# A change to a kernel

A Trainium2 kernel in raw Bass. Each change is traced through the code before it is run; then its result is given, and at the end why.

## The inputs

From the reference program:

~~~python
kernel_name = 'mk_cond_resid_d4_seqx_r4_03d825'
~~~

The reference program's inputs, by name, type and shape:

~~~text
x: float32 [64, 64, 512]
itok_B_1_198: int32 [64]
itok_B_0_7: int32 [64]
itok_B_0_6: int32 [64]
itok_B_0_3: int32 [64]
L0_cond_weights: float32 [200, 64, 64]
L1_cond_weights: float32 [8, 64, 64]
L2_cond_W: float32 [512, 512]
L2_cond_A: float32 [8, 16, 512]
L2_cond_Bm: float32 [8, 512, 16]
L2_cond_scalings: float32 [8]
L3_cond_W_base: float32 [512, 512]
L3_cond_Wt: float32 [512, 512]
L3_cond_A: float32 [4, 16, 512]
L3_cond_B_w: float32 [4, 512, 16]
L3_cond_Wp: float32 [512, 512]
L3_cond_scaling: float32 [4]
~~~

## The kernel

This version passes the check below.

~~~python
from contextlib import ExitStack
import concourse.bass as bass
from concourse import mybir
F32 = mybir.dt.float32
F32R = mybir.dt.float32r
I32 = mybir.dt.int32
ALU = mybir.AluOpType
ACT = mybir.ActivationFunctionType
ET = mybir.EngineType
NP = 32
KC = 4
NX = 4
NS = 4
NTA = 4
NV = 8
NM = 4
NY = 4
NO = 3
NU = 2
WARM = 5
QB = 4
NQ = NP // QB
VL = 4
CL_POOL = (0, 3)
A3T, B2T, B3T, A2T = 0, 256, 768, 1024
WA_COLS = 1536
ID, MB, MK, SC2, SC3, I2 = 0, 128, 130, 134, 135, 136
CC_COLS = 200
VROWS = 576
RG = 4
def build(nc, xT, wa, cc, w2, wbt, wt, wpt, w0t, w1, ivec, ireg, out):
    vd = nc.dram_tensor("v_table", (2 * VROWS, 512), F32).ap()
    vdh, vdl = vd[0:VROWS], vd[VROWS:2 * VROWS]
    with ExitStack() as ctx:
        def sb(name, shape, dt=F32):
            return ctx.enter_context(nc.sbuf_tensor(name, shape, dt))
        def sem(name):
            return ctx.enter_context(nc.semaphore(name))
        X = sb("X", [128, NX, 2, KC, 128])
        XS = sb("XS", [128, NS, KC, 256], F32R)
        FH = sb("FH", [128, KC, 512], F32R)
        FL = sb("FL", [128, KC, 512], F32R)
        TA2 = sb("TA2", [128, 8, 8, 16], F32R)
        TE = sb("TE", [128, 4, 8, 16], F32R)
        TAP = sb("TAP", [128, NTA, 8, 64], F32R)
        VP = sb("VP", [128, NV, 512], F32R)
        G3S = VP[:, :, :].rearrange("p (k h) n -> p k h n", h=2)
        BD0 = sb("BD0", [128, 2 * QB, 128])
        BD1 = sb("BD1", [128, 2 * QB, 128])
        W1I = sb("W1I", [128, 8, 64])
        MS = sb("MS", [128, NM, 2, 128], F32R)
        YS = sb("YS", [128, NY, 2, 512], F32R)
        W2S = YS
        OUT = sb("OUT", [128, NO, 2, 512])
        WPT = OUT[:, 0:2, :, :].rearrange("p a b n -> p (a b) n")
        B2S = sb("B2S", [128, KC, 2, 128], F32R)
        B3S = sb("B3S", [128, KC, 2, 64], F32R)
        A3S = sb("A3S", [128, KC, 2, 64], F32R)
        CU = sb("CU", [128, NU, 256])
        DU = sb("DU", [128, NU, 256])
        UU = sb("UU", [128, NU, 128])
        US = sb("US", [128, NU, 2, 128], F32R)
        WA = sb("WA", [128, WA_COLS])
        CC = sb("CC", [128, CC_COLS])
        W2 = sb("W2", [128, KC, 512])
        G3 = sb("G3", [128, KC, 512])
        WT = sb("WT", [128, KC, 512])
        T = WT
        W1R = sb("W1R", [128, 8, 64])
        PT = sb("PT", [128, KC, 2, 64])
        PTS = sb("PTS", [128, KC, 2, 64], F32R)
        HB = sb("HB", [128, 128], F32R)
        BPM = sb("BPM", [128, 4, 128], F32R)
        T3 = sb("T3", [128, 2, 512])
        BC = T3[:, 0, :]
        V3T = sb("V3T", [128, 2, 512], F32R)
        V2U = sb("V2U", [128, 512])
        PST = V2U
        WPS = sb("WPS", [128, KC, 2, 512], F32R)
        VTS = WPS
        IV = sb("IV", [128, 65], I32)
        IX = sb("IX", [128, 32], I32)
        IR = sb("IR", [1, 256], I32)
        bank = {n: ctx.enter_context(nc.psum_tensor(n, [128, 512], F32))
                for n in ("Y0", "Y1", "Y2", "Z0", "Z1", "U0", "U1", "M")}
        FB = [bank[n] for n in ("Y0", "Y1", "Z0", "Z1")]
        V2B, PB, V3B, BPB, PSB = bank["Y2"], bank["U0"], bank["U1"], bank["M"], bank["M"]
        CB = [bank[n] for n in ("U0", "U1", "M", "Y2")]
        BASEB, BTB = bank["U0"], bank["U1"]
        LASTB = [bank[f"Y{(NP - 3) % 3}"], bank[f"Y{(NP - 2) % 3}"]]
        def yb(i):
            return bank[f"Y{i % 3}"]
        def zb(i):
            return bank[f"Z{i % 2}"]
        def ub(i):
            return bank[f"U{i % 2}"]
        def f32(ap):
            return ap.bitcast(F32)
        def wa_k(at, n, k):
            return WA[:, at + n * k:at + n * (k + 1)]
        def ta2(h):
            return TA2[:, :, :, :].rearrange("p a (k h) r -> p h k a r", h=2)[:, h]
        def te(h):
            return TE[:, :, :, :].rearrange("p e (k h) r -> p h k e r", h=2)[:, h]
        def columns(h):
            return slice(256 * h, 256 * h + 256)
        sc2, sc3 = CC[:, SC2:SC2 + 1], CC[:, SC3:SC3 + 1]
        a2v = WA[:, A2T:A2T + 512].rearrange("p (k a r) -> p k a r", k=KC, a=8)
        b2v = WA[:, B2T:B2T + 512].rearrange("p (k n) -> p k n", k=KC)
        a3v = WA[:, A3T:A3T + 256].rearrange("p (k n) -> p k n", k=KC)
        b3v = WA[:, B3T:B3T + 256].rearrange("p (k n) -> p k n", k=KC)
        ptb = PB[:, 0:256].rearrange("p (k n) -> p k n", k=KC)
        btb = BTB[:, 0:256].rearrange("p (k e r) -> p k e r", k=KC, e=4)
        dma_ir, dma_iv, dma_cc, dma_wa, dma_a2t, dma_w1, dma_vt = (
            sem(f"dma_{n}") for n in ("ir", "iv", "cc", "wa", "a2t", "w1", "vt"))
        dma_w2 = [sem(f"dma_w2_{k}") for k in range(KC)]
        dma_wbt = [sem(f"dma_wbt_{k}") for k in range(KC)]
        dma_wt = [sem(f"dma_wt_{k}") for k in range(KC)]
        dma_wpt = [sem(f"dma_wpt_{k}") for k in range(KC)]
        dma_x = [sem(f"dma_x{s}") for s in range(NX)]
        dma_out = [sem(f"dma_out{s}") for s in range(NO)]
        dma_v = [sem(f"dma_v{s}") for s in range(NV)]
        dma_bd = [sem(f"dma_bd{s}") for s in range(2)]
        pe_warm, pe_ps, pe_p, pe_v3, pe_bp, pe_v2, pe_c, pe_base, pe_f, pe_bt = (
            sem(f"pe_{n}") for n in ("warm", "ps", "p", "v3", "bp", "v2", "c", "base", "f", "bt"))
        pe_m, pe_lr1, pe_main, pe_lr2, pe_left, pe_last = (
            sem(f"pe_{n}") for n in ("m", "lr1", "main", "lr2", "left", "last"))
        act_w2h, act_g3h, act_b2h, act_b3h, act_a3h, act_wth, act_pst, act_wph, act_pt, act_v3x, act_bph, act_v3h = (
            sem(f"act_{n}") for n in ("w2h", "g3h", "b2h", "b3h", "a3h", "wth", "pst", "wph", "pt", "v3x", "bph", "v3h"))
        act_a2h, act_v2u, act_ch, act_bc, act_fh, act_bth = (
            sem(f"act_{n}") for n in ("a2h", "v2u", "ch", "bc", "fh", "bth"))
        act_xh, act_mh, act_cu, act_uh, act_yh, act_out, act_last = (
            sem(f"act_{n}") for n in ("xh", "mh", "cu", "uh", "yh", "out", "last"))
        dve_zero, dve_g2, dve_g3, dve_g3h, dve_w2l, dve_g3l, dve_b2l, dve_b3l, dve_ix = (
            sem(f"dve_{n}") for n in ("zero", "g2", "g3", "g3h", "w2l", "g3l", "b2l", "b3l", "ix"))
        dve_wpl, dve_ptl, dve_v3a, dve_bpl, dve_bpm, dve_v3l, dve_a2l, dve_t, dve_cl = (
            sem(f"dve_{n}") for n in ("wpl", "ptl", "v3a", "bpl", "bpm", "v3l", "a2l", "t", "cl"))
        dve_fl, dve_btl, dve_w1i, dve_a3l, dve_wtl = (sem(f"dve_{n}") for n in ("fl", "btl", "w1i", "a3l", "wtl"))
        dve_xl, dve_tap, dve_ml, dve_du, dve_uu, dve_ul, dve_yl, dve_out = (
            sem(f"dve_{n}") for n in ("xl", "tap", "ml", "du", "uu", "ul", "yl", "out"))
        pool_zero, pool_cl, pool_bd = (sem(f"pool_{n}") for n in ("zero", "cl", "bd"))
        def wait_cl(eng, e):
            if e in CL_POOL:
                eng.wait_ge(pool_cl, CL_POOL.index(e) + 1)
            else:
                eng.wait_ge(dve_cl, e + 1 - sum(j < e for j in CL_POOL))
        def wait_out_slot(eng, g):
            if g >= NO:
                eng.wait_ge(dma_out[g % NO], 16 * (g // NO))
        I0R, I1R, IAR, IER = 0, 64, 128, 192
        def table_rows(eng_t, off, count, most):
            return nc.values_load_multi_w_load_instructions(
                IR[0:1, off:off + count], engines=[eng_t], min_val=0, max_val=most,
                skip_runtime_bounds_check_because="rows of the adapter tables, by the reference")[1]
        block = ctx.enter_context(nc.Block())
        @block.sync
        def _(sp):
            def load_x(g):
                if g >= NX:
                    sp.wait_ge(dve_xl, 2 * (g - NX) + 2)
                sp.dma_start(X[:, g % NX, :, :, :], xT[g]).then_inc(dma_x[g % NX], 16)
            def load_w2(k):
                sp.dma_start(W2[:, k, :], w2[:, k, :]).then_inc(dma_w2[k], 16)
            def load_g3(k):
                sp.dma_start(G3[:, k, :], wbt[:, k, :]).then_inc(dma_wbt[k], 16)
            sp.dma_start(CC[:, :], cc).then_inc(dma_cc, 16)
            load_w2(0)
            load_w2(1)
            load_g3(1)
            sp.dma_start(WA[:, 0:A2T], wa[:, 0:A2T]).then_inc(dma_wa, 16)
            for k in range(KC):
                sp.dma_start(WT[:, k, :], wt[:, k, :]).then_inc(dma_wt[k], 16)
            for k in range(KC):
                sp.dma_start(WPT[:, k, :], wpt[:, k, :]).then_inc(dma_wpt[k], 16)
            rows = {}
            def load_rows(q):
                a = table_rows(ET.SP, I0R + 2 * QB * q, 2 * QB, 199)
                b = table_rows(ET.SP, I1R + 2 * QB * q, 2 * QB, 7)
                for j in range(2 * QB):
                    rows[2 * QB * q + j] = (a[j], b[j])
            def load_w0(i):
                if i >= 2 * QB:
                    sp.wait_ge(pe_m, i - 2 * QB + 1)
                for b in range(2):
                    h = slice(64 * b, 64 * b + 64)
                    sp.dma_start(BD0[h, i % (2 * QB), h],
                                 w0t[bass.DynSlice(rows[2 * i + b][0], 1), :, :].rearrange("o r n -> (o r) n")
                                 ).then_inc(dma_bd[(i // QB) % 2], 16)
            def load_w1(i):
                for b in range(2):
                    h = slice(64 * b, 64 * b + 64)
                    sp.dma_start(BD1[h, i % (2 * QB), h],
                                 W1I[h, bass.DynSlice(rows[2 * i + b][1], 1), :].rearrange("p o n -> p (o n)")
                                 ).then_inc(dma_bd[(i // QB) % 2], 16)
            for k in range(2, KC):
                load_g3(k)
                load_w2(k)
            for h in range(2):
                sp.dma_start(W1R[64 * h:64 * h + 64, :, :], w1).then_inc(dma_w1, 16)
            load_x(0)
            sp.dma_start(WA[:, A2T:WA_COLS], wa[:, A2T:WA_COLS]).then_inc(dma_a2t, 16)
            load_x(1)
            sp.wait_ge(dma_ir, 16)
            sp.wait_ge(pool_zero, 1)
            load_rows(0)
            for i in range(QB):
                load_w0(i)
            sp.wait_ge(dve_w1i, 1)
            for i in range(QB):
                load_w1(i)
            sp.wait_ge(dve_v3l, 1)
            sp.dma_start(vd.rearrange("(h r) n -> r h n", h=2)[512:576], f32(V3T[0:64, :, :])).then_inc(dma_vt, 16)
            for e in range(4):
                sp.wait_ge(act_ch, e + 1)
                sp.dma_start(vdh[128 * e:128 * e + 128], f32(VTS[:, e, 0, :])).then_inc(dma_vt, 16)
            for e in (0, 1, 2, 3):
                wait_cl(sp, e)
                sp.dma_start(vdl[128 * e:128 * e + 128], f32(VTS[:, e, 1, :])).then_inc(dma_vt, 16)
            for g in range(2, NX):
                load_x(g)
            load_rows(1)
            for i in range(QB, 2 * QB):
                load_w0(i)
                load_w1(i)
            for g in range(NP // 2 - 2):
                if g + NX < NP // 2:
                    load_x(g + NX)
                if g + QB < NP // 2:
                    if g % 2 == 0:
                        load_rows(g // 2 + 2)
                    for i in (2 * g + 2 * QB, 2 * g + 2 * QB + 1):
                        load_w0(i)
                        load_w1(i)
                sp.wait_ge(act_out, 2 * g + 2)
                sp.dma_start(out[256 * g:256 * g + 256, :].rearrange("(j p) n -> p j n", p=128),
                             OUT[:, g % NO, :, :]).then_inc(dma_out[g % NO], 16)
            for i in range(NP - 4, NP - 2):
                sp.wait_ge(act_out, i + 1)
                sp.dma_start(out[128 * i:128 * i + 128, :], OUT[:, (i // 2) % NO, i % 2, :]
                             ).then_inc(dma_out[(i // 2) % NO], 16)
            i, slot = NP - 2, (NP // 2 - 1) % NO
            sp.wait_ge(dve_out, 1)
            sp.dma_start(out[128 * i:128 * i + 128, :], OUT[:, slot, 0, :]).then_inc(dma_out[slot], 16)
            i = NP - 1
            sp.wait_ge(act_last, 1)
            sp.dma_start(out[128 * i:128 * i + 128, columns(0)], OUT[:, slot, 1, columns(0)]
                         ).then_inc(dma_out[slot], 16)
            for s in range(NO):
                parts = [2 if g == NP // 2 - 2 else 3 if g == NP // 2 - 1 else 1 for g in range(s, NP // 2, NO)]
                sp.wait_ge(dma_out[s], 16 * sum(parts))
        @block.tensor
        def _(pe):
            pe.wait_ge(dve_zero, 1)
            z = UU[:, :, :].rearrange("p a n -> p (a n)")
            for n in range(WARM):
                pe.matmul(V2B[:, 0:256], UU[:, 0, :], z, start=True, stop=True)
            pe.matmul(V2B[:, 0:128], UU[:, 0, :], z[:, 0:128], start=True, stop=True).then_inc(pe_warm, 1)
            def f_terms(k, l, r, c):
                return pe.matmul(FB[c][:, :], W2S[:, k, l, 128 * c:128 * c + 128], G3S[:, k, r, :],
                                 start=(k + l + r == 0), stop=(k == KC - 1 and r == 1))
            def f_high(k):
                if k == 0:
                    pe.wait_ge(dve_g3h, 1)
                else:
                    pe.wait_ge(act_g3h, k)
                    pe.wait_ge(act_w2h, k + 2)
                for c in (1, 2, 3, 0):
                    if k == 0 and c < 2:
                        pe.wait_ge(act_w2h, 2 - c)
                    f_terms(k, 0, 0, c)
            def f_low2(k):
                pe.wait_ge(dve_w2l, k + 1)
                for c in range(KC):
                    f_terms(k, 1, 0, c)
            def f_low3(k):
                pe.wait_ge(dve_g3l, k + 1)
                for c in range(KC):
                    f_terms(k, 0, 1, c)
            def v2(k):
                pe.wait_ge(dve_g3l, k + 1)
                for l, r in ((0, 0), (0, 1), (1, 0)):
                    last = pe.matmul(V2B[:, :], B2S[:, k, l, :], G3S[:, k, r, :],
                                     start=(k + l + r == 0), stop=(k == KC - 1 and l == 1))
                return last
            f_high(0)
            f_low3(0)
            f_low2(0)
            f_high(1)
            f_low2(1)
            f_low3(1)
            pe.wait_ge(dve_b2l, 1)
            pe.wait_ge(pe_warm, 1)
            v2(0)
            v2(1)
            pe.wait_ge(dve_a3l, 1)
            for k in range(KC):
                pe.wait_ge(dve_wtl, k + 1)
                for r, half in enumerate((FH, FL)):
                    last = pe.matmul(PSB[:, :], A3S[:, k, :, :].rearrange("p h n -> p (h n)"), half[:, k, :],
                                     start=(k + r == 0), stop=(k + r == KC))
            last.then_inc(pe_ps, 1)
            pe.wait_ge(dve_b3l, 1)
            for k in range(KC):
                pe.wait_ge(dve_wpl, k + 1)
                for r in range(2):
                    last = pe.matmul(V3B[:, :], B3S[:, k, :, :].rearrange("p h n -> p (h n)"), WPS[:, k, r, :],
                                     start=(k + r == 0), stop=(k + r == KC))
            last.then_inc(pe_v3, 1)
            pe.wait_ge(act_pst, 1)
            pe.wait_ge(dma_cc, 16)
            for c in range(KC):
                last = pe.matmul(ptb[:, c, :], PST[:, 128 * c:128 * c + 128], CC[:, I2:I2 + 64],
                                 start=True, stop=True)
            last.then_inc(pe_p, 1)
            f_high(2)
            f_low2(2)
            f_low3(2)
            pe.wait_ge(act_pt, 2)
            pe.wait_ge(dma_wa, 16)
            for k in range(KC):
                last = pe.matmul(BPB[:, 0:128], PT[:, k, :, :].rearrange("p o n -> p (o n)"), wa_k(B2T, 128, k),
                                 start=(k == 0), stop=(k == KC - 1))
            last.then_inc(pe_bp, 1)
            v2(2)
            v2(3).then_inc(pe_v2, 1)
            pe.wait_ge(dve_bpm, 1)
            pe.wait_ge(dve_v3l, 1)
            for e in range(4):
                if e == 3:
                    pe.wait_ge(act_v2u, 1)
                pe.matmul(CB[e][:, :], BPM[:, e, :], V3T[:, 0, :], start=True, stop=False)
                pe.matmul(CB[e][:, :], BPM[:, e, :], V3T[:, 1, :], start=False, stop=True).then_inc(pe_c, 1)
            pe.wait_ge(dve_ptl, 1)
            pe.wait_ge(dve_w2l, KC)
            pe.wait_ge(dve_t, 1)
            for k in range(KC):
                for r in range(2):
                    last = pe.matmul(BASEB[:, :], PTS[:, k, :, :].rearrange("p h n -> p (h n)"), W2S[:, k, r, :],
                                     start=(k + r == 0), stop=(k + r == KC))
            last.then_inc(pe_base, 1)
            for c in range(KC):
                f_terms(KC - 1, 0, 0, c)
                f_terms(KC - 1, 1, 0, c)
                f_terms(KC - 1, 0, 1, c).then_inc(pe_f, 1)
            pe.wait_ge(act_bc, 1)
            pe.wait_ge(dve_t, 2)
            for c in range(KC):
                last = pe.matmul(BTB[:, 64 * c:64 * c + 64], BC[:, 128 * c:128 * c + 128], CC[:, I2:I2 + 64],
                                 start=True, stop=True)
            last.then_inc(pe_bt, 1)
            def main(i):
                pe.wait_ge(dve_xl, i + 1)
                if i == 2:
                    pe.wait_ge(dve_t, 4)
                elif i >= 3:
                    pe.wait_ge(dve_yl, i - 2)
                for k in range(KC):
                    if i == 0:
                        pe.wait_ge(dve_fl, k + 1)
                    hi, lo = XS[:, i % NS, k, 0:128], XS[:, i % NS, k, 128:256]
                    pe.matmul(yb(i)[:, :], hi, FH[:, k, :], start=(k == 0), stop=False)
                    pe.matmul(yb(i)[:, :], hi, FL[:, k, :], start=False, stop=False)
                    last = pe.matmul(yb(i)[:, :], lo, FH[:, k, :], start=False, stop=False)
                last.then_inc(pe_main, 1)
            def m(j):
                pe.wait_ge(pool_bd, 2 * j // QB + 1)
                if j == 0:
                    pe.wait_ge(dve_t, 3)
                else:
                    pe.wait_ge(dve_ml, j)
                for b in range(2):
                    s = (2 * j + b) % (2 * QB)
                    pe.matmul(bank["M"][:, 128 * b:128 * b + 128], BD0[:, s, :], BD1[:, s, :],
                              start=True, stop=True).then_inc(pe_m, 1)
            def lr1(i):
                pe.wait_ge(dve_xl, i + 1)
                pe.wait_ge(dve_tap, i + 1)
                if i >= 2:
                    pe.wait_ge(dve_du, i - 1)
                for k in range(KC):
                    last = pe.matmul(ub(i)[:, 0:256],
                                     TAP[:, i % NTA, 2 * k:2 * k + 2, :].rearrange("p h n -> p (h n)"),
                                     XS[:, i % NS, k, :], start=(k == 0), stop=(k == KC - 1))
                last.then_inc(pe_lr1, 1)
            def lr2(i):
                pe.wait_ge(dve_ul, i + 1)
                pe.wait_ge(dma_v[i % NV], 16 * (i // NV + 1))
                pe.matmul(yb(i)[:, :], US[:, i % NU, 0, :], VP[:, i % NV, :], start=False, stop=False)
                pe.matmul(yb(i)[:, :], US[:, i % NU, 1, :], VP[:, i % NV, :], start=False, stop=True
                          ).then_inc(pe_lr2, 1)
            def left_terms(o, i, c):
                mh, ml = MS[:, i % NM, 0, :], MS[:, i % NM, 1, :]
                pe.matmul(o, mh, YS[:, i % NY, 0, c], start=True, stop=False)
                pe.matmul(o, mh, YS[:, i % NY, 1, c], start=False, stop=False)
                return pe.matmul(o, ml, YS[:, i % NY, 0, c], start=False, stop=True)
            def left(i):
                pe.wait_ge(dve_yl, i + 1)
                pe.wait_ge(dve_ml, i // 2 + 1)
                if i >= 2:
                    pe.wait_ge(act_out, i - 1)
                left_terms(zb(i)[:, :], i, slice(0, 512)).then_inc(pe_left, 1)
            main(0)
            m(0)
            main(1)
            lr1(0)
            lr1(1)
            main(2)
            lr2(0)
            lr1(2)
            lr2(1)
            lr1(3)
            m(1)
            for i in range(3, NP - 1):
                main(i)
                lr2(i - 1)
                lr1(i + 1)
                if i % 2 and i > 3:
                    m(i // 2)
                left(i - 3)
            lr2(NP - 2)
            m(NP // 2 - 1)
            left(NP - 4)
            main(NP - 1)
            lr2(NP - 1)
            left(NP - 3)
            left(NP - 2)
            pe.wait_ge(dve_yl, NP)
            for h in range(2):
                left_terms(LASTB[h][:, 0:256], NP - 1, columns(h)).then_inc(pe_last, 1)
        @block.scalar
        def _(act):
            def copy(out_, in_):
                return act.activation(out_, in_, ACT.Copy)
            def xh(i):
                g = i // 2
                act.wait_ge(dma_x[g % NX], 16 * (g // NX + 1))
                if i >= NS:
                    act.wait_ge(pe_main, i - NS + 1)
                    act.wait_ge(pe_lr1, i - NS + 1)
                copy(XS[:, i % NS, :, 0:128], X[:, g % NX, i % 2, :, :]).then_inc(act_xh, 1)
            def cu(i):
                act.wait_ge(pe_lr1, i + 1)
                if i >= NU:
                    act.wait_ge(dve_du, i - NU + 1)
                copy(CU[0:64, i % NU, :], ub(i)[64:128, 0:256])
                copy(CU[64:128, i % NU, :], ub(i)[0:64, 0:256]).then_inc(act_cu, 1)
            def uh(i):
                act.wait_ge(dve_uu, i + 1)
                if i >= NU:
                    act.wait_ge(pe_lr2, i - NU + 1)
                for b in range(2):
                    c = slice(64 * b, 64 * b + 64)
                    last = act.activation(US[:, i % NU, 0, c], UU[:, i % NU, c], ACT.Copy,
                                          scale=CC[:, MB + b:MB + b + 1])
                last.then_inc(act_uh, 1)
            def mh(j):
                act.wait_ge(pe_m, 2 * j + 2)
                if 2 * j >= NM:
                    act.wait_ge(pe_left, 2 * j - NM + 2)
                s = 2 * j % NM
                copy(MS[:, s:s + 2, 0, :], bank["M"][:, 0:256].rearrange("p (b n) -> p b n", b=2)).then_inc(act_mh, 1)
            def yh(i):
                act.wait_ge(pe_lr2, i + 1)
                if i >= NY:
                    act.wait_ge(pe_left, i - NY + 1)
                copy(YS[:, i % NY, 0, :], yb(i)[:, :]).then_inc(act_yh, 1)
            def out_copy(i):
                act.wait_ge(pe_left, i + 1)
                wait_out_slot(act, i // 2)
                copy(OUT[:, (i // 2) % NO, i % 2, :], zb(i)[:, :]).then_inc(act_out, 1)
            def w2h(k):
                act.wait_ge(dve_g2, k + 1)
                copy(W2S[:, k, 0, :], W2[:, k, :]).then_inc(act_w2h, 1)
            def g3h(k):
                act.wait_ge(dve_g3, k + 1)
                copy(G3S[:, k, 0, :], G3[:, k, :]).then_inc(act_g3h, 1)
            def ch(e):
                act.wait_ge(dve_t, e + 1)
                copy(VTS[:, e, 0, :], T[:, e, :]).then_inc(act_ch, 1)
            def fh(c):
                act.wait_ge(pe_f, c + 1)
                copy(FH[:, c, :], FB[c][:, :]).then_inc(act_fh, 1)
            act.dma_start(G3[:, 0, :], wbt[:, 0, :]).then_inc(dma_wbt[0], 16)
            act.wait_ge(dma_w2[0], 16)
            copy(W2S[:, 0, 0, 128:512], W2[:, 0, 128:512]).then_inc(act_w2h, 1)
            act.wait_ge(dve_g2, 1)
            copy(W2S[:, 0, 0, 0:128], W2[:, 0, 0:128]).then_inc(act_w2h, 1)
            w2h(1)
            g3h(1)
            act.wait_ge(dma_wa, 16)
            copy(B2S[:, :, 0, :], b2v).then_inc(act_b2h, 1)
            copy(A3S[:, :, 0, :], a3v).then_inc(act_a3h, 1)
            copy(B3S[:, :, 0, :], b3v).then_inc(act_b3h, 1)
            for k in range(KC):
                act.wait_ge(dma_wt[k], 16)
                copy(FH[:, k, :], WT[:, k, :]).then_inc(act_wth, 1)
            for k in range(KC):
                act.wait_ge(dma_wpt[k], 16)
                copy(WPS[:, k, 0, :], WPT[:, k, :]).then_inc(act_wph, 1)
            act.wait_ge(pe_ps, 1)
            copy(PST[:, :], PSB[:, :]).then_inc(act_pst, 1)
            g3h(2)
            w2h(2)
            act.wait_ge(pe_v3, 1)
            copy(T3[0:64, 0, :], V3B[64:128, :])
            copy(T3[64:128, 0, :], V3B[0:64, :]).then_inc(act_v3x, 1)
            act.wait_ge(pe_p, 1)
            copy(PTS[:, :, 0, :], ptb).then_inc(act_pt, 1)
            copy(PT[:, :, :, :], ptb.rearrange("p k (o n) -> p k o n", o=1).broadcast_to([128, KC, 2, 64])
                 ).then_inc(act_pt, 1)
            g3h(3)
            act.wait_ge(dma_cc, 16)
            act.wait_ge(dve_v3a, 1)
            act.activation(V3T[:, 0, :], T3[:, 1, :], ACT.Copy, scale=sc3).then_inc(act_v3h, 1)
            w2h(3)
            act.wait_ge(pe_bp, 1)
            copy(HB[:, :], BPB[:, 0:128]).then_inc(act_bph, 1)
            act.wait_ge(dma_a2t, 16)
            copy(ta2(0), a2v).then_inc(act_a2h, 1)
            act.wait_ge(pe_v2, 1)
            act.activation(V2U[:, :], V2B[:, :], ACT.Copy, scale=sc2).then_inc(act_v2u, 1)
            xh(0)
            ch(0)
            ch(1)
            ch(2)
            ch(3)
            act.wait_ge(pe_base, 1)
            copy(BC[:, :], BASEB[:, :]).then_inc(act_bc, 1)
            for c in range(KC):
                fh(c)
            act.wait_ge(pe_bt, 1)
            copy(te(0), btb).then_inc(act_bth, 1)
            xh(1)
            mh(0)
            xh(2)
            cu(0)
            cu(1)
            uh(0)
            uh(1)
            xh(3)
            yh(0)
            xh(4)
            yh(1)
            cu(2)
            xh(5)
            uh(2)
            for i in range(3, NP):
                cu(i)
                if i % 2 == 0:
                    mh(i // 2 - 1)
                if i > 3:
                    out_copy(i - 4)
                uh(i)
                if i + 3 < NP:
                    xh(i + 3)
                yh(i - 1)
            mh(NP // 2 - 1)
            out_copy(NP - 4)
            yh(NP - 1)
            out_copy(NP - 3)
            slot = (NP // 2 - 1) % NO
            act.wait_ge(pe_last, 1)
            wait_out_slot(act, NP // 2 - 1)
            copy(OUT[:, slot, 1, columns(0)], LASTB[0][:, 0:256]).then_inc(act_last, 1)
            act.wait_ge(dve_out, 2)
            act.dma_start(out[128 * (NP - 1):128 * NP, columns(1)], OUT[:, slot, 1, columns(1)]
                          ).then_inc(dma_out[slot], 16)
        @block.vector
        def _(dve):
            rows = {}
            def load_rows(g):
                a = table_rows(ET.DVE, IAR + 2 * RG * g, 2 * RG, 7)
                e = table_rows(ET.DVE, IER + 2 * RG * g, 2 * RG, 3)
                for b in range(2 * RG):
                    rows[2 * RG * g + b] = (a[b], e[b])
            def minus(dst, src, high):
                return dve.tensor_tensor(dst, src, f32(high), ALU.subtract)
            def xl(i):
                dve.wait_ge(act_xh, i + 1)
                minus(XS[:, i % NS, :, 128:256], X[:, (i // 2) % NX, i % 2, :, :],
                      XS[:, i % NS, :, 0:128]).then_inc(dve_xl, 1)
            def tap(i):
                if i >= NTA:
                    dve.wait_ge(pe_lr1, i - NTA + 1)
                if i == 0:
                    dve.wait_ge(dve_btl, 1)
                    dve.wait_ge(dve_a2l, 1)
                for b in range(2):
                    a, e = rows[2 * i + b]
                    c = 32 * b
                    dve.tensor_copy(TAP[:, i % NTA, :, c:c + 16],
                                    TA2[:, bass.DynSlice(a, 1), :, :].rearrange("p o k r -> p (o k) r"))
                    last = dve.tensor_copy(TAP[:, i % NTA, :, c + 16:c + 32],
                                           TE[:, bass.DynSlice(e, 1), :, :].rearrange("p o k r -> p (o k) r"))
                last.then_inc(dve_tap, 1)
            def du(i):
                dve.wait_ge(act_cu, i + 1)
                if i >= NU:
                    dve.wait_ge(dve_uu, i - NU + 1)
                dve.tensor_tensor(DU[:, i % NU, :], ub(i)[:, 0:256], CU[:, i % NU, :], ALU.add).then_inc(dve_du, 1)
            def uu(i):
                dve.wait_ge(dve_du, i + 1)
                if i == 0:
                    dve.wait_ge(pe_warm, 1)
                if i >= NU:
                    dve.wait_ge(act_uh, i - NU + 1)
                    dve.wait_ge(dve_ul, i - NU + 1)
                d = DU[:, i % NU, :]
                dve.tensor_tensor(UU[:, i % NU, :], d[:, 0:128], d[:, 128:256], ALU.add).then_inc(dve_uu, 1)
            def ul(i):
                dve.wait_ge(act_uh, i + 1)
                for b in range(2):
                    c = slice(64 * b, 64 * b + 64)
                    last = dve.scalar_tensor_tensor(out=US[:, i % NU, 1, c], in0=UU[:, i % NU, c],
                                                    scalar=CC[:, MB + b:MB + b + 1],
                                                    in1=f32(US[:, i % NU, 0, c]), op0=ALU.mult, op1=ALU.subtract)
                last.then_inc(dve_ul, 1)
            def ml(j):
                dve.wait_ge(act_mh, j + 1)
                s = 2 * j % NM
                minus(MS[:, s:s + 2, 1, :], bank["M"][:, 0:256].rearrange("p (b n) -> p b n", b=2),
                      MS[:, s:s + 2, 0, :]).then_inc(dve_ml, 1)
            def yl(i):
                dve.wait_ge(act_yh, i + 1)
                minus(YS[:, i % NY, 1, :], yb(i)[:, :], YS[:, i % NY, 0, :]).then_inc(dve_yl, 1)
            def g2(k):
                d = W2[:, k, 128 * k:128 * k + 128]
                dve.wait_ge(dma_w2[k], 16)
                dve.tensor_tensor(d, d, CC[:, ID:ID + 128], ALU.add).then_inc(dve_g2, 1)
            def g3(k):
                d = G3[:, k, 128 * k:128 * k + 128]
                dve.wait_ge(dma_wbt[k], 16)
                dve.tensor_tensor(d, d, CC[:, ID:ID + 128], ALU.add).then_inc(dve_g3, 1)
            def w2l(k):
                dve.wait_ge(act_w2h, k + 2)
                minus(W2S[:, k, 1, :], W2[:, k, :], W2S[:, k, 0, :]).then_inc(dve_w2l, 1)
            def g3l(k):
                if k == 0:
                    dve.wait_ge(dve_g3h, 1)
                else:
                    dve.wait_ge(act_g3h, k)
                minus(G3S[:, k, 1, :], G3[:, k, :], G3S[:, k, 0, :]).then_inc(dve_g3l, 1)
            def t(e):
                dve.wait_ge(pe_c, e + 1)
                if e == 0:
                    dve.wait_ge(act_v2u, 1)
                dve.scalar_tensor_tensor(out=T[:, e, :], in0=CB[e][:, :], scalar=sc2, in1=V2U[:, :],
                                         op0=ALU.mult, op1=ALU.add).then_inc(dve_t, 1)
            def cl(e):
                dve.wait_ge(act_ch, e + 1)
                minus(VTS[:, e, 1, :], T[:, e, :], VTS[:, e, 0, :]).then_inc(dve_cl, 1)
            def fl(c):
                dve.wait_ge(act_fh, c + 1)
                minus(FL[:, c, :], FB[c][:, :], FH[:, c, :]).then_inc(dve_fl, 1)
            dve.memset(UU[:, :, :], 0.0).then_inc(dve_zero, 1)
            dve.wait_ge(dma_cc, 16)
            g3(0)
            dve.wait_ge(dve_g3, 1)
            dve.tensor_copy(G3S[:, 0, 0, :], G3[:, 0, :]).then_inc(dve_g3h, 1)
            g2(0)
            g3l(0)
            w2l(0)
            g2(1)
            g3(1)
            w2l(1)
            g3l(1)
            dve.wait_ge(act_b2h, 1)
            minus(B2S[:, :, 1, :], b2v, B2S[:, :, 0, :]).then_inc(dve_b2l, 1)
            dve.wait_ge(act_a3h, 1)
            minus(A3S[:, :, 1, :], a3v, A3S[:, :, 0, :]).then_inc(dve_a3l, 1)
            dve.wait_ge(act_b3h, 1)
            minus(B3S[:, :, 1, :], b3v, B3S[:, :, 0, :]).then_inc(dve_b3l, 1)
            dve.wait_ge(dma_iv, 16)
            dve.tensor_scalar(IX[:, :], IV[:, 0:32], 16.0, None, ALU.mult)
            dve.tensor_scalar(IV[:, 32:64], IV[:, 32:64], 128.0, None, ALU.mult).then_inc(dve_ix, 1)
            dve.wait_ge(dve_ix, 1)
            dve.tensor_tensor(IX[:, :], IX[:, :], IV[:, 32:64], ALU.add).then_inc(dve_ix, 1)
            dve.wait_ge(dve_ix, 2)
            dve.tensor_tensor(IX[:, :], IX[:, :], IV[:, 64:65].broadcast_to([128, 32]), ALU.add
                              ).then_inc(dve_ix, 1)
            for k in range(KC):
                dve.wait_ge(act_wth, k + 1)
                minus(FL[:, k, :], WT[:, k, :], FH[:, k, :]).then_inc(dve_wtl, 1)
            for k in range(KC):
                dve.wait_ge(act_wph, k + 1)
                minus(WPS[:, k, 1, :], WPT[:, k, :], WPS[:, k, 0, :]).then_inc(dve_wpl, 1)
            g3(2)
            g2(2)
            g3(3)
            g3l(2)
            w2l(2)
            g2(3)
            dve.wait_ge(dma_w1, 32)
            dve.tensor_tensor(W1I[:, :, :], W1R[:, :, :],
                              CC[:, I2:I2 + 64].rearrange("p (o n) -> p o n", o=1).broadcast_to([128, 8, 64]),
                              ALU.add).then_inc(dve_w1i, 1)
            dve.wait_ge(act_v3x, 1)
            dve.tensor_tensor(T3[:, 1, :], V3B[:, :], T3[:, 0, :], ALU.add).then_inc(dve_v3a, 1)
            g3l(3)
            dve.wait_ge(act_pt, 2)
            minus(PTS[:, :, 1, :], PT[:, :, 0, :], PTS[:, :, 0, :]).then_inc(dve_ptl, 1)
            dve.wait_ge(act_v3h, 1)
            dve.scalar_tensor_tensor(out=V3T[:, 1, :], in0=T3[:, 1, :], scalar=sc3, in1=f32(V3T[:, 0, :]),
                                     op0=ALU.mult, op1=ALU.subtract).then_inc(dve_v3l, 1)
            dve.wait_ge(act_bph, 1)
            minus(HB[64:128, :], BPB[64:128, 0:128], HB[64:128, :]).then_inc(dve_bpl, 1)
            dve.wait_ge(dve_bpl, 1)
            dve.tensor_tensor(BPM[:, :, :], f32(HB[:, :]).rearrange("p (o n) -> p o n", o=1).broadcast_to([128, 4, 128]),
                              CC[:, MK:MK + 4].rearrange("p (e o) -> p e o", o=1).broadcast_to([128, 4, 128]),
                              ALU.mult).then_inc(dve_bpm, 1)
            w2l(3)
            t(0)
            t(1)
            t(2)
            t(3)
            cl(1)
            cl(2)
            xl(0)
            for c in range(KC):
                fl(c)
            dve.wait_ge(act_bth, 1)
            minus(te(1), btb, te(0)).then_inc(dve_btl, 1)
            xl(1)
            dve.wait_ge(act_a2h, 1)
            minus(ta2(1), a2v, ta2(0)).then_inc(dve_a2l, 1)
            dve.wait_ge(dma_ir, 16)
            load_rows(0)
            tap(0)
            tap(1)
            xl(2)
            tap(2)
            ml(0)
            tap(3)
            load_rows(1)
            du(0)
            uu(0)
            du(1)
            uu(1)
            ul(0)
            ul(1)
            tap(4)
            xl(3)
            yl(0)
            xl(4)
            yl(1)
            du(2)
            uu(2)
            xl(5)
            ul(2)
            for i in range(3, NP):
                du(i)
                uu(i)
                if i % 2 == 0:
                    ml(i // 2 - 1)
                ul(i)
                if i + 2 < NP:
                    if (i + 2) % RG == 0:
                        load_rows((i + 2) // RG)
                    tap(i + 2)
                if i + 3 < NP:
                    xl(i + 3)
                yl(i - 1)
            ml(NP // 2 - 1)
            yl(NP - 1)
            i = NP - 2
            dve.wait_ge(pe_left, i + 1)
            wait_out_slot(dve, i // 2)
            dve.tensor_copy(OUT[:, (i // 2) % NO, 0, :], zb(i)[:, :]).then_inc(dve_out, 1)
            dve.wait_ge(pe_last, 2)
            dve.tensor_copy(OUT[:, (i // 2) % NO, 1, columns(1)], LASTB[1][:, 0:256]).then_inc(dve_out, 1)
        @block.gpsimd
        def _(pool):
            def gather_v(i):
                if i >= VL:
                    pool.wait_ge(pe_lr2, i - VL + 1)
                pool.indirect_dma_start(out=f32(VP[:, i % NV, :]), out_offset=None, in_=vd,
                                        in_offset=bass.IndirectOffsetOnAxis(ap=IX[:, i:i + 1], axis=0)
                                        ).then_inc(dma_v[i % NV], 16)
            def diagonals(q):
                pool.wait_ge(dma_bd[q % 2], 16 * 4 * QB * (q // 2 + 1))
                r = slice(QB * (q % 2), QB * (q % 2) + QB)
                pool.tensor_tensor(BD0[:, r, :], BD0[:, r, :],
                                   CC[:, ID:ID + 128].rearrange("p (o n) -> p o n", o=1).broadcast_to([128, QB, 128]),
                                   ALU.add).then_inc(pool_bd, 1)
            def cl(e):
                pool.wait_ge(act_ch, e + 1)
                pool.tensor_tensor(VTS[:, e, 1, :], T[:, e, :], f32(VTS[:, e, 0, :]), ALU.subtract).then_inc(pool_cl, 1)
            pool.dma_start(IR[:, :], ireg).then_inc(dma_ir, 16)
            pool.dma_start(IV[:, :], ivec).then_inc(dma_iv, 16)
            pool.memset(BD0[:, :, :], 0.0)
            pool.memset(BD1[:, :, :], 0.0).then_inc(pool_zero, 1)
            pool.wait_ge(dma_cc, 16)
            cl(CL_POOL[0])
            pool.wait_ge(dve_xl, 1)
            cl(CL_POOL[1])
            diagonals(0)
            pool.wait_ge(dve_ix, 3)
            pool.wait_ge(dma_vt, 16 * 9)
            pool.wait_ge(pe_f, KC)
            for i in range(VL):
                gather_v(i)
            diagonals(1)
            for i in range(VL, NP):
                if i % QB == 1 and i // QB >= 2:
                    diagonals(i // QB)
                gather_v(i)
def kernel(x, itok_B_1_198, itok_B_0_7, itok_B_0_6, itok_B_0_3, L0_cond_weights, L1_cond_weights,
           L2_cond_W, L2_cond_A, L2_cond_Bm, L2_cond_scalings, L3_cond_W_base, L3_cond_Wt, L3_cond_A,
           L3_cond_B_w, L3_cond_Wp, L3_cond_scaling):
    import numpy as np
    import concourse.bacc as bacc
    from concourse.bass_utils import run_bass_kernel_spmd
    f = lambda a: np.asarray(a)
    x = f(x)
    i0, i1, ia, ie = (f(a) for a in (itok_B_1_198, itok_B_0_7, itok_B_0_6, itok_B_0_3))
    def chunks(m):
        n = m.shape[1]
        return m.reshape(4, 128, n).transpose(1, 0, 2).reshape(128, 4 * n)
    a2, b2, a3, b3 = f(L2_cond_A), f(L2_cond_Bm), f(L3_cond_A), f(L3_cond_B_w)
    wa = np.concatenate([
        chunks(a3.transpose(2, 0, 1).reshape(512, 64)),
        chunks(b2.transpose(1, 0, 2).reshape(512, 128)),
        chunks(b3.transpose(1, 0, 2).reshape(512, 64)),
        chunks(a2.transpose(2, 0, 1).reshape(512, 128))], axis=1)
    p = np.arange(128)
    masks = ((p // 32) % 2)[:, None] == np.arange(2)[None, :]
    mk = ((p // 16) % 4)[:, None] == np.arange(4)[None, :]
    sc2 = np.repeat(f(L2_cond_scalings), 16)[:, None]
    sc3 = np.concatenate([np.repeat(f(L3_cond_scaling), 16)] * 2)[:, None]
    eye = np.eye(64, dtype=np.float32)
    cc = np.concatenate([np.eye(128, dtype=np.float32), masks.astype(np.float32), mk.astype(np.float32),
                         sc2, sc3, np.concatenate([eye, eye])], axis=1)
    xT = x.reshape(4096, 512).T.reshape(4, 128, 16, 2, 128).transpose(2, 1, 3, 0, 4)
    layer = (p // 16) % 2
    icon = ((p // 64) * VROWS + layer * 512 + p % 16)[:, None].astype(np.int32)
    two, zero = (np.repeat(v.reshape(32, 2).T, 16, axis=0).reshape(2, 16, 32) for v in (ie, np.zeros_like(ie)))
    one = np.repeat(ia.reshape(32, 2).T, 16, axis=0).reshape(2, 16, 32)
    ivec = np.concatenate([
        np.concatenate([np.stack([one, two], axis=1).reshape(64, 32)] * 2),
        np.concatenate([np.stack([two, zero], axis=1).reshape(64, 32)] * 2),
        icon], axis=1)
    ireg = np.concatenate([i0, i1, ia, ie])[None, :]
    arrays = {
        "xT": xT, "wa": wa, "cc": cc,
        "w2": chunks(f(L2_cond_W)), "wbt": chunks(f(L3_cond_W_base).T),
        "wt": chunks(f(L3_cond_Wt)), "wpt": chunks(f(L3_cond_Wp).T),
        "w0t": f(L0_cond_weights).transpose(0, 2, 1),
        "w1": f(L1_cond_weights).transpose(1, 0, 2),
        "ivec": ivec, "ireg": ireg,
    }
    arrays = {n: np.ascontiguousarray(a) for n, a in arrays.items()}
    nc = bacc.Bacc("TRN2", target_bir_lowering=False, num_devices=1)
    ap = {n: nc.dram_tensor(n, a.shape, mybir.dt.from_np(a.dtype), kind="ExternalInput").ap()
          for n, a in arrays.items()}
    out = nc.dram_tensor("out", (64, 64, 512), F32, kind="ExternalOutput").ap()
    for n in ("w2", "wbt", "wt", "wpt"):
        ap[n] = ap[n].rearrange("p (k n) -> p k n", k=4)
    build(nc, **ap, out=out.rearrange("b c t -> (b c) t"))
    r = run_bass_kernel_spmd(nc, [arrays], core_ids=[0])
    return r.results[0]["out"]
~~~

## The check

Each version is built for the chip and then run in the instruction-level simulator with its race detector on. The run must end, and the outputs must be finite and agree with the reference within bounds. A version can fail by a data race, a semaphore race, a deadlock, NaN or inf, wrong values, a read of memory that it has not written, or a refusal by the build. The simulator fills memory that was never written with NaN and refuses most reads of bytes that still belong to an earlier tile. The race detector takes semaphore waits and drains, with what follows from them, as order. Queue order serves between TensorE's matmuls and transposes, except in the row-tile case below; on another engine it does not order a compute instruction's write after an earlier compute instruction's read, whatever the distance. It also counts as data races, when nothing orders them, two engines on one PSUM bank and 32-partition quadrant, reads included; two matmuls from different row tiles of one tiling mode into one bank and quadrant; and two Pool instructions in which different Q7 cores both read or both write the same 16 partitions, the cores being counted from each operand's start partition. A wait on an engine's compute instruction covers its earlier compute instructions. Most reads of SBUF or PSUM bytes last written under another tensor's name are refused, padding included.

## Change 1, to the kernel above

~~~diff
--- before.py
+++ after.py
@@ -87,7 +87,8 @@
         V2B, PB, V3B, BPB, PSB = bank["Y2"], bank["U0"], bank["U1"], bank["M"], bank["M"]
         CB = [bank[n] for n in ("U0", "U1", "M", "Y2")]
         BASEB, BTB = bank["U0"], bank["U1"]
-        LASTB = [bank[f"Y{(NP - 3) % 3}"], bank[f"Y{(NP - 2) % 3}"]]
+        LASTY = [bank[f"Y{(NP - 1) % 3}"], bank[f"Y{(NP - 3) % 3}"]]
+        LASTB = [bank[f"Y{(NP - 2) % 3}"], bank["U0"]]
         def yb(i):
             return bank[f"Y{i % 3}"]
         def zb(i):
@@ -239,7 +240,7 @@
                 sp.dma_start(out[128 * i:128 * i + 128, :], OUT[:, (i // 2) % NO, i % 2, :]
                              ).then_inc(dma_out[(i // 2) % NO], 16)
             i, slot = NP - 2, (NP // 2 - 1) % NO
-            sp.wait_ge(dve_out, 1)
+            sp.wait_ge(act_out, i + 1)
             sp.dma_start(out[128 * i:128 * i + 128, :], OUT[:, slot, 0, :]).then_inc(dma_out[slot], 16)
             i = NP - 1
             sp.wait_ge(act_last, 1)
@@ -388,17 +389,15 @@
                 pe.matmul(yb(i)[:, :], US[:, i % NU, 0, :], VP[:, i % NV, :], start=False, stop=False)
                 pe.matmul(yb(i)[:, :], US[:, i % NU, 1, :], VP[:, i % NV, :], start=False, stop=True
                           ).then_inc(pe_lr2, 1)
-            def left_terms(o, i, c):
-                mh, ml = MS[:, i % NM, 0, :], MS[:, i % NM, 1, :]
-                pe.matmul(o, mh, YS[:, i % NY, 0, c], start=True, stop=False)
-                pe.matmul(o, mh, YS[:, i % NY, 1, c], start=False, stop=False)
-                return pe.matmul(o, ml, YS[:, i % NY, 0, c], start=False, stop=True)
             def left(i):
                 pe.wait_ge(dve_yl, i + 1)
                 pe.wait_ge(dve_ml, i // 2 + 1)
                 if i >= 2:
                     pe.wait_ge(act_out, i - 1)
-                left_terms(zb(i)[:, :], i, slice(0, 512)).then_inc(pe_left, 1)
+                mh, ml = MS[:, i % NM, 0, :], MS[:, i % NM, 1, :]
+                pe.matmul(zb(i)[:, :], mh, YS[:, i % NY, 0, :], start=True, stop=False)
+                pe.matmul(zb(i)[:, :], mh, YS[:, i % NY, 1, :], start=False, stop=False)
+                pe.matmul(zb(i)[:, :], ml, YS[:, i % NY, 0, :], start=False, stop=True).then_inc(pe_left, 1)
             main(0)
             m(0)
             main(1)
@@ -420,13 +419,31 @@
             lr2(NP - 2)
             m(NP // 2 - 1)
             left(NP - 4)
-            main(NP - 1)
-            lr2(NP - 1)
             left(NP - 3)
+            i = NP - 1
+            pe.wait_ge(dve_xl, NP)
+            for h in range(2):
+                o, c = LASTY[h][:, 0:256], columns(h)
+                pe.wait_ge(dve_yl, NP - 3 + h)
+                for k in range(KC):
+                    hi, lo = XS[:, i % NS, k, 0:128], XS[:, i % NS, k, 128:256]
+                    pe.matmul(o, hi, FH[:, k, c], start=(k == 0), stop=False)
+                    pe.matmul(o, hi, FL[:, k, c], start=False, stop=False)
+                    pe.matmul(o, lo, FH[:, k, c], start=False, stop=False)
+                if h == 0:
+                    pe.wait_ge(dve_ul, NP)
+                    pe.wait_ge(dma_v[i % NV], 16 * (i // NV + 1))
+                pe.matmul(o, US[:, i % NU, 0, :], VP[:, i % NV, c], start=False, stop=False)
+                pe.matmul(o, US[:, i % NU, 1, :], VP[:, i % NV, c], start=False, stop=True).then_inc(pe_lr2, 1)
             left(NP - 2)
-            pe.wait_ge(dve_yl, NP)
+            mh, ml = MS[:, i % NM, 0, :], MS[:, i % NM, 1, :]
             for h in range(2):
-                left_terms(LASTB[h][:, 0:256], NP - 1, columns(h)).then_inc(pe_last, 1)
+                o, c = LASTB[h][:, 0:256], columns(h)
+                pe.wait_ge(act_yh, NP + h)
+                pe.matmul(o, mh, YS[:, i % NY, 0, c], start=True, stop=False)
+                pe.matmul(o, ml, YS[:, i % NY, 0, c], start=False, stop=False)
+                pe.wait_ge(dve_yl, NP + h)
+                pe.matmul(o, mh, YS[:, i % NY, 1, c], start=False, stop=True).then_inc(pe_last, 1)
         @block.scalar
         def _(act):
             def copy(out_, in_):
@@ -556,13 +573,16 @@
                 yh(i - 1)
             mh(NP // 2 - 1)
             out_copy(NP - 4)
-            yh(NP - 1)
             out_copy(NP - 3)
+            i = NP - 1
+            for h in range(2):
+                act.wait_ge(pe_lr2, NP + h)
+                copy(YS[:, i % NY, 0, columns(h)], LASTY[h][:, 0:256]).then_inc(act_yh, 1)
+            out_copy(NP - 2)
             slot = (NP // 2 - 1) % NO
             act.wait_ge(pe_last, 1)
-            wait_out_slot(act, NP // 2 - 1)
             copy(OUT[:, slot, 1, columns(0)], LASTB[0][:, 0:256]).then_inc(act_last, 1)
-            act.wait_ge(dve_out, 2)
+            act.wait_ge(dve_out, 1)
             act.dma_start(out[128 * (NP - 1):128 * NP, columns(1)], OUT[:, slot, 1, columns(1)]
                           ).then_inc(dma_out[slot], 16)
         @block.vector
@@ -761,11 +781,11 @@
                     xl(i + 3)
                 yl(i - 1)
             ml(NP // 2 - 1)
-            yl(NP - 1)
-            i = NP - 2
-            dve.wait_ge(pe_left, i + 1)
+            i = NP - 1
+            for h in range(2):
+                dve.wait_ge(act_yh, NP + h)
+                minus(YS[:, i % NY, 1, columns(h)], LASTY[h][:, 0:256], YS[:, i % NY, 0, columns(h)]).then_inc(dve_yl, 1)
             wait_out_slot(dve, i // 2)
-            dve.tensor_copy(OUT[:, (i // 2) % NO, 0, :], zb(i)[:, :]).then_inc(dve_out, 1)
             dve.wait_ge(pe_last, 2)
             dve.tensor_copy(OUT[:, (i // 2) % NO, 1, columns(1)], LASTB[1][:, 0:256]).then_inc(dve_out, 1)
         @block.gpsimd
~~~

### Trace

1. The diff by hunk.
 - Banks: `LASTY` = [Y(31%3), Y(29%3)] = [Y1, Y2], and `LASTB` = [Y(30%3), U0] = [Y0, U0].
 - SP: the store of row block 30 waits `act_out` ≥ 31 instead of `dve_out` ≥ 1.
 - PE: `left_terms` is folded into `left`.
 - PE tail: main(31) and lr2(31) are split into column halves on Y1 and Y2, with two `pe_lr2` increments. left(29) moves ahead of them. The last products go to Y0 and U0 behind `act_yh` and `dve_yl` waits.
 - ACT: yh(31) becomes two half copies, `out_copy(30)` is added, one `wait_out_slot` goes, and the `dve_out` wait drops to 1.
 - DVE: yl(31) becomes two halves, and the copy of block 30 goes, with its `pe_left` wait.

2. Counts first. Before the tail, lr2(0..30) gives `pe_lr2` = 31; the halves give 32 and 33. ACT waits `NP + h` = 32, 33. yh(0..30) gives `act_yh` = 31, since trip i=31 runs yh(30); the halves give 32 and 33, which DVE and PE await. `dve_yl` likewise goes 31, 32, 33, and PE waits 32 and 33. For a first trip, main(3) waits `dve_yl` ≥ 1, and a middle main(16) waits 14; both are unaltered. Every value awaited is produced exactly.

3. Is Y1 free when half 0 starts with `start=True`? Its last user is block 28, since 28%3=1. `pe.wait_ge(dve_yl, NP - 3 + h)` is 29 at h=0, so yl(28) is finished, and yl(28) itself waited for `act_yh` 29, the ACT read. At h=1 the value is 30, which is yl(29), the last reader of Y2. Both are free of readers. The clear of written-bits covers each bank, but no other group is open in either one. The PSUM page of the Trainium skill says that the first matmul clears a whole 2 KiB bank, and here each half has its own bank.

4. Operands of the halves: XS slot 3 is behind `dve_xl` 32, whose low part follows the ACT high part. US slot 1 is behind `dve_ul` 32, whose ul(31) waited `act_uh` 32. VP slot 7 needs 16*(31//8+1) = 64, the fourth gather on that slot. FH and FL are resident. Half 1 inherits the waits of half 0 from PE order. The shapes are 256 moving columns into 256 fp32 columns.

5. YS slot 3 was last read by left(27). The old `yh(31)` carried a wait for `pe_left` ≥ 28, and this is gone. Does something else hold the ACT write? `out_copy(NP - 3)` now stands before the half copies and waits `pe_left` ≥ 30, which covers left(27). It also covers yl(27), because left(27) waited `dve_yl` 28. DVE writes the low half after `act_yh` 32, so it follows the same chain.

6. Could ACT, DVE and PE meet on a bank while the halves overlap? ACT reads Y1 after `pe_lr2` 32 while PE writes Y2. DVE reads Y1 only after `act_yh` 32, when ACT has finished with Y1; ACT may then read Y2 after `pe_lr2` 33. DVE reads Y2 after `act_yh` 33. left(30) writes Z0, and out_copy(30) reads Z0 after `pe_left` 31. The three are always on different banks or ordered.

7. Z0 and Z1: left(29) waits `act_out` 28, which is out_copy(27), the last read of Z1. left(30) waits `act_out` 29, which is out_copy(28), the last read of Z0. ACT provides them before it needs either product.

8. Y0 for the final half 0 was last read by yh(30) and yl(30). left(30) waits `dve_yl` 31 before it, so both reads are done. U0 for half 1 is new. lr1(30) was its last writer, and cu(30) and du(30) its last readers; lr1(31) uses U1. The same `dve_yl` 31 covers du(30), as yl(30) comes later on DVE, and du(30) waited `act_cu` 31. U0 is therefore idle when PE restarts it.

9. Final operands: MS slot 3 is written by mh(15) and ml(15), since s = 30%4 = 2 and two slots are filled. left(30) waits `dve_ml` 16, and the final matmuls follow it. The high columns of YS are behind `act_yh` 32 or 33, and the low columns behind `dve_yl` 32 or 33. The three products mh·hi, ml·hi and mh·lo are the earlier ones in another order. The stop flags move accordingly.

10. Deadlock around the moved left(29): it needs `dve_yl` 30 (DVE trip 30), `dve_ml` 15 and `act_out` 28. ACT trip 31 runs cu(31) with `pe_lr1` 32, out_copy(27) with `pe_left` 28, then uh(31) with `pe_lr2` 30 and yh(30) with `pe_lr2` 31. PE issued all of those before left(28), except lr2(30), which is also ahead of it. mh(15) needs `pe_m` 32 and `pe_left` 28. left(28) needs `act_out` 27 only. Then out_copy(28), out_copy(29), half copies and out_copy(30) follow PE's order left(28), left(29), half 0, half 1, left(30). PE then awaits `act_yh`, issued by ACT ahead of out_copy(30). No cycle appears.

11. OUT slot 0, group 15: out_copy(30) waits `dma_out[0]` ≥ 16*5 = 80, for groups 0, 3, 6, 9 and 12. The removed ACT wait is thus repeated earlier on that engine. DVE keeps its own. `act_out` reaches 31 with out_copy(30), matching SP's `act_out` ≥ 31. `dve_out` has one increment and one wait of 1, and the ACT store of columns 256..511 follows it. The final SP total for slot 0 is 5+3 = 8 transfers, 128, which are still issued.

12. Can the sixth transfer on `dma_out[0]` confuse the DVE wait for 80? SP issues it only after `act_out` 31, which follows ACT's own wait for all five earlier transfers. The sixth cannot contribute to reaching 80; the DVE wait is met by the same five in every schedule. The DMA page's warning in the Trainium skill about two transfers in flight filling one count does not apply to this threshold.

13. Last reads: ACT reads Y0 after `pe_last` 1 while PE may write U0; DVE reads U0 after `pe_last` 2. They write disjoint OUT columns. All PSUM operands are handled by ACT, DVE or PE. `i`, `mh`, `ml`, `o` and `c` in the PE block shadow no function used later.

14. No fault stands. The riskiest new access is the reuse of U0 for the last half, closed by left(30)'s `pe.wait_ge(dve_yl, i + 1)` at 31. Next comes the YS slot 3 rewrite, closed by out_copy(29)'s `pe_left` 30. The forecast is a pass, with small residual doubt over how the detector views step 12.

Verdict before the run: it passes the check (chance of passing: 91 in 100).

### Result

The version passed the check. It also gave the right result on a Trainium2 chip.

## Why change 1 passed

A near version failed with a data race:

~~~text
PsumBankConflict: PSUM bank conflict (core 0): DVE READ(Y1) and the earlier Activation READ(Y1) both use PSUM bank 1, partitions 0-31, and nothing orders them: the earlier instruction is Activation instruction #278 and engine DVE is only synchronized with Activation instructions through #277.
Prior Instruction I-3169 : ACT Activation out=[dt.float32r@YS_set+3328:[[4096, 128], [1, 256]]] in=[dt.float32@Y1_set+256:[[512, 128], [1, 256]], 0, 1, 0] func=ActivationFunctionType.Copy  update:S[act_yh]++1
[cut]
~~~

From that version to this one:

~~~diff
--- before.py
+++ after.py
@@ -88,5 +88,6 @@
         CB = [bank[n] for n in ("U0", "U1", "M", "Y2")]
         BASEB, BTB = bank["U0"], bank["U1"]
-        LASTB = [bank[f"Y{(NP - 3) % 3}"], bank[f"Y{(NP - 2) % 3}"]]
+        LASTY = [bank[f"Y{(NP - 1) % 3}"], bank[f"Y{(NP - 3) % 3}"]]
+        LASTB = [bank[f"Y{(NP - 2) % 3}"], bank["U0"]]
         def yb(i):
             return bank[f"Y{i % 3}"]
@@ -420,8 +421,20 @@
             left(NP - 4)
             left(NP - 3)
-            main(NP - 1)
-            lr2(NP - 1)
+            i = NP - 1
+            pe.wait_ge(dve_xl, NP)
+            for h in range(2):
+                o, c = LASTY[h][:, 0:256], columns(h)
+                pe.wait_ge(dve_yl, NP - 3 + h)
+                for k in range(KC):
+                    hi, lo = XS[:, i % NS, k, 0:128], XS[:, i % NS, k, 128:256]
+                    pe.matmul(o, hi, FH[:, k, c], start=(k == 0), stop=False)
+                    pe.matmul(o, hi, FL[:, k, c], start=False, stop=False)
+                    pe.matmul(o, lo, FH[:, k, c], start=False, stop=False)
+                if h == 0:
+                    pe.wait_ge(dve_ul, NP)
+                    pe.wait_ge(dma_v[i % NV], 16 * (i // NV + 1))
+                pe.matmul(o, US[:, i % NU, 0, :], VP[:, i % NV, c], start=False, stop=False)
+                pe.matmul(o, US[:, i % NU, 1, :], VP[:, i % NV, c], start=False, stop=True).then_inc(pe_lr2, 1)
             left(NP - 2)
-            i = NP - 1
             mh, ml = MS[:, i % NM, 0, :], MS[:, i % NM, 1, :]
             for h in range(2):
@@ -563,7 +576,7 @@
             out_copy(NP - 3)
             i = NP - 1
-            act.wait_ge(pe_lr2, NP)
             for h in range(2):
-                copy(YS[:, i % NY, 0, columns(h)], yb(i)[:, columns(h)]).then_inc(act_yh, 1)
+                act.wait_ge(pe_lr2, NP + h)
+                copy(YS[:, i % NY, 0, columns(h)], LASTY[h][:, 0:256]).then_inc(act_yh, 1)
             out_copy(NP - 2)
             slot = (NP // 2 - 1) % NO
@@ -772,5 +785,5 @@
             for h in range(2):
                 dve.wait_ge(act_yh, NP + h)
-                minus(YS[:, i % NY, 1, columns(h)], yb(i)[:, columns(h)], YS[:, i % NY, 0, columns(h)]).then_inc(dve_yl, 1)
+                minus(YS[:, i % NY, 1, columns(h)], LASTY[h][:, 0:256], YS[:, i % NY, 0, columns(h)]).then_inc(dve_yl, 1)
             wait_out_slot(dve, i // 2)
             dve.wait_ge(pe_last, 2)
~~~

The easiest place to break is the split of block 31 into column halves, because ACT copies the second half while DVE subtracts the first. `LASTY = [bank[f"Y{(NP - 1) % 3}"], bank[f"Y{(NP - 3) % 3}"]]` puts the halves in Y1 and Y2. DVE touches Y1 only after `act_yh` 32, when ACT's Y1 copy is done. ACT's next copy reads Y2, and DVE waits for 33 before it follows.

The near version copied `yb(i)[:, columns(h)]` twice, so both halves lay in Y1. Its message prints ACT's I-3169 reading `Y1_set+256`, the second half, with DVE ordered only through ACT #277, likely the first half copy. The DVE instruction is not printed; it is likely the first `minus`. Disjoint columns do not help. The deciding rule is stated by the check and the message, and by the PSUM skill page: two engines on one bank and quadrant collide, reads included.

Y2 is free because PE waits `dve_yl` 30 before half 1, which covers yl(29). The final product in U0 is safe because left(30) waits `dve_yl` 31, and du(30) stands before yl(30) on DVE. The version also gave the right result on a chip; the near version on a chip is not run.

The trace in hindsight. The forecast was right. Step 6 decided it: the halves lie in separate banks, and `act_yh` 32 orders the Y1 reads. The near version had the same `act_yh` waits on DVE; what it lacked was the separate bank for the second half. Steps 3 and 8 close the reuse of Y2, Y0 and U0.

Step 10 is false in "left(28) needs `act_out` 27 only". The code of `left` also waits `dve_yl` 29 and `dve_ml` 15 (28//2 + 1). DVE meets both in trips 29 and 30 through yl(28) and ml(14), so the absence of a cycle stands.

The pass settles the doubt kept in step 14 about step 12: the wait for 80 on `dma_out[0]` is accepted. No step rested on left-out lines.

To carry over. When a PSUM result is split into column halves so that one engine can read a half while another reads the other, check that each half has its own bank, or that a wait orders the two reads. Then check the last readers of every bank borrowed for it.
